# A change to a kernel

A Trainium2 kernel in raw Bass. Each change is traced through the code before it is run; then its result is given, and at the end why.

## The inputs

From the reference program:

~~~python
kernel_name = 'mk_flamingo_gated_d4_seqx_r8_1d4021'
~~~

The reference program's inputs, by name, type and shape:

~~~text
x: float32 [8, 256, 128]
ctx_1024: float32 [8, 256, 128]
mask_BxS2_if0: int32 [8, 256]
g_xattn: float32 [4]
g_ffn: float32 [4]
L0_ffn_ew: float32 [6, 3]
L0_ffn_act_w: float32 [6]
L0_ffn_We: float32 [20, 128, 128]
L0_ffn_be: float32 [20, 128]
L0_ffn_Wq: float32 [6, 128, 128]
L0_ffn_Wk: float32 [6, 128, 128]
L0_ffn_Wv: float32 [6, 128, 128]
L0_ffn_Wo: float32 [6, 128, 128]
L0_ffn_ln_g: float32 [128]
L0_ffn_ln_b: float32 [128]
L1_xattn_ln_gamma: float32 [128]
L1_xattn_ln_beta: float32 [128]
L1_xattn_w_q: float32 [128, 1024]
L1_xattn_w_kv: float32 [128, 2048]
L1_xattn_w_out: float32 [1024, 128]
L1_xattn_b_out: float32 [128]
L1_xattn_gate: float32 [1]
L1_ffn_clip_x: float32 [1]
L1_ffn_clip_down: float32 [1]
L1_ffn_w_gate: float32 [352, 128]
L1_ffn_w_up: float32 [352, 128]
L1_ffn_w_down: float32 [128, 352]
L2_xattn_W: float32 [128, 128]
L2_xattn_b: float32 [128]
L2_ffn_w1: float32 [512, 128]
L2_ffn_b1: float32 [512]
L2_ffn_w2: float32 [128, 512]
L2_ffn_b2: float32 [128]
L3_xattn_Wq: float32 [128, 128]
L3_xattn_bq: float32 [128]
L3_xattn_Wk: float32 [128, 128]
L3_xattn_bk: float32 [128]
L3_xattn_Wv: float32 [128, 128]
L3_xattn_bv: float32 [128]
L3_xattn_Wo: float32 [128, 128]
L3_xattn_bo: float32 [128]
L3_ffn_r1_w: float32 [64, 134]
L3_ffn_r1_b: float32 [64]
L3_ffn_r2_w: float32 [32, 64]
L3_ffn_w_up: float32 [32, 512, 128]
L3_ffn_w_down: float32 [32, 128, 256]
L3_ffn_a_up: float32 [16, 256, 128]
L3_ffn_a_down: float32 [16, 128, 128]
~~~

## The kernel

This version passes the check below. Parts that the changes do not touch are left out, as marked.

~~~python
from contextlib import ExitStack
import numpy as np
import concourse.bass as bass
from concourse import mybir
from concourse.alu_op_type import AluOpType as ALU
F32 = mybir.dt.float32
BF16 = mybir.dt.bfloat16
F32R = mybir.dt.float32r
U32 = mybir.dt.uint32
I32 = mybir.dt.int32
ACT = mybir.ActivationFunctionType
AX = mybir.AxisListType.X
RMAX = bass.bass_isa.ReduceOp.max
ds = bass.ds
P = 128
B, S, D = 8, 256, 128
NT = B * S // P
# ... lines 18 to 21 left out
class Flow:
# ... lines 23 to 34 left out
    def own(self, sem):
        n = self.name
        self.parts_in, self.kept = sem(n + "_parts_in"), sem(n + "_kept")
        self.stk_full, self.stk_hi, self.stk_done = sem(n + "_stk_full"), sem(n + "_stk_hi"), sem(n + "_stk_done")
        self.nmax_full, self.nmax_out = sem(n + "_nmax_full"), sem(n + "_nmax_out")
        self.top_in = [sem(n + "_top_in_first"), sem(n + "_top_in_second")]
        self.slots_in = [sem(f"{n}_slots_in_{k}") for k in range(self.ring)]
# ... lines 42 to 106 left out
def flamingo(nc, T, out):
    with ExitStack() as ctx:
        def sb(name, shape, dt=F32, scope=ctx):
            return scope.enter_context(nc.sbuf_tensor(name, shape, dt))
        sems = {}
        def sem(name):
            if name not in sems:
                sems[name] = ctx.enter_context(nc.semaphore(name))
            return sems[name]
        banks = ctx.enter_context(nc.psum_tensor("bank", [P, 8, 512], F32))
        bank = [banks[:, i, :] for i in range(8)]
        bank16 = [b.bitcast(BF16) for b in bank]
        ident = sb("ident", [P, P])
# ... lines 120 to 128 left out
        V = sb("V", [P, NT * 16 * 32])
# ... lines 130 to 163 left out
        stage_done = sem("stage_done")
        dma_in = sem("dma_in")
        dma_out = sem("dma_out")
        full = {"A": sem("full_act"), "D": sem("full_dve")}
        evac = {"A": sem("evac_act"), "D": sem("evac_dve")}
        ln_ask, ln_answer = sem("ln_ask"), sem("ln_answer")
        dve_chain, act_chain, pool_chain = sem("dve_chain"), sem("act_chain"), sem("pool_chain")
        sm_full, max_done = sem("sm_full"), sem("max_done")
        for L in attentions:
            L.own(sem)
        st_full, exp_done, pv_done, norm_done = sem("st_full"), sem("exp_done"), sem("pv_done"), sem("norm_done")
        ot_free, rt_full = sem("ot_free"), sem("rt_full")
        mean_ask, mean_full = sem("mean_ask"), sem("mean_full")
        class Seat:
# ... lines 178 to 187 left out
            def link(self, ins):
                self.links += 1
                ins.then_inc(self.chain, 1)
                self.eng.wait_ge(self.chain, self.links)
            def barrier(self):
                self.barriers += 1
                self.eng.drain().then_inc(stage_done, 1)
                self.eng.wait_ge(stage_done, 5 * self.barriers)
            def settle(self):
                for who in "AD":
                    if self.emptied[who]:
                        self.eng.wait_ge(evac[who], self.emptied[who])
            def follow(self):
                for who in "AD":
                    past = [c for w, c in self.uses[:-3] if w == who]
                    if past:
                        self.eng.wait_ge(evac[who], past[-1])
# ... lines 205 to 209 left out
            def fill(self, who):
                j = self.next_bank(who)
                if j >= 8:
                    w, c = self.uses[j - 8]
                    self.eng.wait_ge(evac[w], c)
                return j % 8
            def take(self, who, me):
                j = self.next_bank(who)
                if who != me:
                    return None
                self.eng.wait_ge(full[me], self.emptied[me])
                return j % 8
        def rstd_dve(v, var, n, eps, scale):
# ... lines 223 to 225 left out
            d.drain().then_inc(ln_ask, 1)
# ... lines 227 to 236 left out
        def bc(ap, shape):
            return ap.to_broadcast(shape)
# ... lines 239 to 265 left out
        t_full, t_done, u_full, u_done = sem("t_full"), sem("t_done"), sem("u_full"), sem("u_done")
        y_full, y_done = sem("y_full"), sem("y_done")
        wd_in, w_full, w_hi, w_done = sem("wd_in"), sem("w_full"), sem("w_hi"), sem("w_done")
# ... lines 269 to 299 left out
        def flow_pool(g, L, base):
            e = g.eng
            for kind, u, j in L.events():
# ... lines 303 to 320 left out
                elif kind == "S" and L.node:
# ... lines 322 to 326 left out
                    for k in range(2):
# ... lines 328 to 331 left out
                        e.tensor_tensor(lo, node, hi.bitcast(F32), ALU.subtract).then_inc(L.parts_in, 1)
        def flow_pe(p, L, base):
# ... lines 334 to 357 left out
            def mask_a(g):
                if g > Pb + 1:
                    pe.wait_ge(max_done, g - 1)
                for t in range(2):
                    o = t * S + t * P
                    for x in range(2):
                        pe.matmul(bank[L.first(g - Pb) + x][:, o:o + P], identb[:, :], cmask[:, 0, :], start=(t == 0), stop=False,
                                  skip_group_check=True)
            for kind, u, j in L.events():
# ... lines 367 to 369 left out
                if kind == "W":
                    b = turning(kind, u, j)
                    pe.wait_ge(wd_in, 2 * u + 2)
                    for k in range(3):
                        e_ = NODES[u][k][0]
                        w = wd[:, k, :] if k < 2 else Wn[:, 2, u, :]
                        pe.matmul(b[:, k * P:(k + 1) * P], WeT[:, e_, :], w, start=True, stop=True,
                                  skip_group_check=True)
                        last = pe.matmul(b[:, 3 * P + k:3 * P + k + 1], w, beT[:, e_:e_ + 1], start=True, stop=True,
                                         skip_group_check=True)
# ... lines 380 to 489 left out
        def flow_act(a, L, base):
            act = a.eng
            Pb, Ub = base["P"], base["U"]
            place = L.banks()
            for kind, u, j in L.events():
# ... lines 495 to 503 left out
                elif kind == "O":
                    act.wait_ge(pv_done, (Pb + L.pairs * u) // 2 + 2 * (j + 1))
                    act.copy(OT[:].rearrange("p k q -> p (k q)"), bank[4]).then_inc(ot_free, 1)
# ... lines 507 to 540 left out
        def flow_dve(v, L, base):
            d = v.eng
            Pb, Ub = base["P"], base["U"]
            place = L.banks()
            for kind, u, j in L.events():
                g = Pb + L.pairs * u + j
                c, n = u // B, u % B
                if kind == "A":
# ... lines 549 to 551 left out
                    A = banks[:, L.first(j):L.first(j) + 2, :]
# ... lines 553 to 576 left out
                elif kind == "R":
                    q = Ub + L.outs * u + j
                    d.wait_ge(rt_full, q + 1)
                    o = bank[place[kind, u, j]].rearrange("p (t x e) -> p t x e", t=2, e=32)
                    R = Rden[:, :, 0:8].unsqueeze(3)
# ... lines 582 to 586 left out
                    d.tensor_tensor(y.rearrange("p t (x d) -> p t x d", d=L.dh), o[:, :, :, 0:L.dh],
                                    bc(R, [P, 2, 8, L.dh]), ALU.mult).then_inc(norm_done, 1)
                elif kind == "W":
                    b = bank[place[kind, u, j]]
# ... lines 591 to 593 left out
                    for k in range(2):
                        d.scalar_tensor_tensor(out=wst[:, par, k, 1, :], in0=b[:, k * P:(k + 1) * P], scalar=e_[k],
                                               in1=wst[:, par, k, 0, :].bitcast(F32), op0=ALU.mult,
                                               op1=ALU.subtract)
# ... lines 598 to 603 left out
        def setup_sp(s):
            e = s.eng
            e.dma_start(X[:], x_rows).then_inc(dma_in, 16)
            e.dma_start(ident[:], T["c_ident"]).then_inc(dma_in, 16)
            e.dma_start(cmaskf[:], T["c_mask"].rearrange("a p k -> p a k")).then_inc(dma_in, 16)
            e.dma_start(bmean[:], T["c_bmean"]).then_inc(dma_in, 16)
            e.dma_start(gates[:, 0:4], T["g_xattn"].rearrange("(a n) -> a n", a=1).to_broadcast([P, 4])).then_inc(dma_in, 16)
            e.dma_start(gates[:, 4:8], T["g_ffn"].rearrange("(a n) -> a n", a=1).to_broadcast([P, 4])).then_inc(dma_in, 16)
# ... lines 612 to 617 left out
        def setup_dve(v):
            v.eng.wait_ge(dma_in, 16 * v.count("in", N_IN))
            v.link(v.eng.tensor_copy(identb[:], ident[:]))
# ... lines 621 to 628 left out
        def rotate(seat, src, dst, tmp):
            e = seat.eng
            for j in range(2):
# ... lines 632 to 635 left out
                c = bc(rope[:, 0, j, :].unsqueeze(1).unsqueeze(1), sh)
                s = bc(rope[:, 1, j, :].unsqueeze(1).unsqueeze(1), sh)
# ... lines 638 to 641 left out
                e.tensor_tensor(ye, t1, t2, ALU.subtract)
# ... lines 643 to 675 left out
        def l0x_dve(v):
# ... lines 677 to 684 left out
            v.link(d.tensor_tensor(xc, xs, bc(bank[0][:, 0:256].unsqueeze(2), sh), ALU.subtract))
# ... lines 686 to 690 left out
            v.link(d.tensor_tensor(xc, xc, bc(st3[:].unsqueeze(2), sh), ALU.mult))
# ... lines 692 to 715 left out
        def transposes_pe(p, src, who="ADAD"):
            for c, w in enumerate(who):
                p.follow()
                b = p.fill(w)
                for k in range(4):
                    last = p.eng.transpose(bank[b][:, k * P:(k + 1) * P], src(4 * c + k), ident[:, :])
                last.then_inc(full[w], 1)
        def cols_pe(p, weight, srcT, who="ADAD"):
            for c, w in enumerate(who):
                p.follow()
                b = p.fill(w)
                p.eng.matmul(bank[b][0:weight.shape[1], :], weight, srcT[:, c * 512:(c + 1) * 512],
                             start=True, stop=True).then_inc(full[w], 1)
        def rows_pe(p, srcT, weight, who="ADAD"):
            for c, w in enumerate(who):
                p.follow()
                b = p.fill(w)
                for k in range(4):
                    t = 4 * c + k
                    last = p.eng.matmul(bank[b][:, k * P:(k + 1) * P], srcT[:, t * P:(t + 1) * P], weight,
                                        start=True, stop=True, skip_group_check=True)
                last.then_inc(full[w], 1)
        def empty(seat, me, put, who="ADAD"):
            for c, w in enumerate(who):
                b = seat.take(w, me)
                if b is not None:
                    put(c, bank[b][:, :]).then_inc(evac[me], 1)
        def put_plain(seat, me, dst):
            def put(c, b):
                o = dst[:, c * 512:(c + 1) * 512]
                return seat.eng.copy(o, b) if me == "A" else seat.eng.tensor_copy(o, b)
# ... lines 747 to 754 left out
        def put_v(seat, me, L):
            def put(c, b):
                o = v_view(L)[:, 4 * c:4 * c + 4, :, 0:L.dh].rearrange("p t h d -> p (t h) d")
                i = b.rearrange("p (x d) -> p x d", d=L.dh)
                return seat.eng.copy(o, i) if me == "A" else seat.eng.tensor_copy(o, i)
# ... lines 760 to 762 left out
        s1 = ExitStack()
        nodes = sb("nodes", [P, 6, B * S], scope=s1)
        WeT = sb("WeT", [P, 20, D], scope=s1)
        spare = V[:, NT * 8 * 32 + 24 * D:NT * 16 * 32].rearrange("p (a c) -> p a c", c=D)
        WeS, lng = spare[:, 0:6], spare[:, 6:8]
# ... lines 768 to 787 left out
        def row_bc(name, n):
            return T[name].rearrange("(a n) -> a n", a=1).to_broadcast([P, n])
        def l0f_sp(s):
            e = s.eng
            loads = [(WeT[:], T["L0_WeT"]),
# ... lines 793 to 797 left out
                     (ew[:], T["L0_ffn_ew"].rearrange("(a c) k -> a (c k)", a=1).to_broadcast([P, 18])),
# ... lines 799 to 810 left out
        def l0f_pool(g):
# ... lines 812 to 815 left out
            for c in range(6):
                e.tensor_tensor(WeS[:, c], WeS[:, c], bc(ew[:, 3 * c:3 * c + 1], [P, D]), ALU.mult)
                g.link(e.tensor_tensor(Wn[:, 3, c], Wn[:, 3, c], bc(actw[:, c:c + 1], [P, D]), ALU.mult))
# ... lines 819 to 845 left out
        def l0f_dve(v):
# ... lines 847 to 861 left out
            v.link(d.tensor_tensor(Qf[:], Qf[:], bc(lng[:, 0].unsqueeze(1), sh_), ALU.mult))
            v.link(d.tensor_tensor(Qf[:], Qf[:], bc(lng[:, 1].unsqueeze(1), sh_), ALU.add))
# ... lines 864 to 868 left out
        s2 = ExitStack()
# ... lines 870 to 889 left out
        p_full, hi_done, lo_done = sem("p_full"), sem("hi_done"), sem("lo_done")
        vch_full, vch_free = sem("vch_full"), sem("vch_free")
        nm_in, nm_full, nm_free = sem("nm_in"), sem("nm_full"), sem("nm_free")
        l1_sm, l1_max, l1_st, l1_exp, l1_pv = sem("l1_sm"), sem("l1_max"), sem("l1_st"), sem("l1_exp"), sem("l1_pv")
        pair_done, key_sum = sem("pair_done"), sem("key_sum")
        eo_full, eo_copy, et_full, eo_free = sem("eo_full"), sem("eo_copy"), sem("et_full"), sem("eo_free")
        def order1():
            out = [("V", 0, 0), ("V", 0, 1), ("V", 1, 0), ("V", 1, 1)]
            for u in range(-1, UNITS):
                a, b = u + 1 < UNITS, u >= 0
                for j in range(4):
# ... lines 901 to 910 left out
                    if b and j >= 2:
                        out.append(("G", u, j - 2))
                    elif u >= 1 and j == 0:
                        out.append(("G", u - 1, 3))
                    if u >= 2 and u % 2 == 0 and j >= 2:
                        out.append(("E" if j == 2 else "T", u // 2 - 1, 0))
                if a:
                    out.append(("A", u + 1, 3))
                if b:
                    out += [("W", u, 3), ("G", u, 2)]
                if a:
                    out.append(("N", u + 1, 0))
            return out + [("G", UNITS - 1, 3), ("E", B - 1, 0), ("T", B - 1, 0)]
# ... lines 924 to 935 left out
        def l1x_pool(g):
            e = g.eng
            def eye(c):
                return bc(ident[:, c:c + 8].unsqueeze(2), [P, 8, P])
# ... lines 940 to 954 left out
        def l1x_pe(p):
# ... lines 956 to 960 left out
            for kind, u, j in order1():
                g = 4 * u + j
                b, r = u // 2, u % 2
                if kind == "P":
                    if g > 0:
                        pe.wait_ge(lo_done, g)
                    w = slice(((4 * r) + j) * P, ((4 * r) + j + 1) * P)
                    pe.matmul(bank[5][:, 0:S], w_q[:, w], xnT[:, b * S:(b + 1) * S],
                              start=True, stop=True, skip_group_check=True)
                    pe.matmul(bank[5][:, S:2 * S], w_kv[:, w], ctxA[:, b * S:(b + 1) * S],
                              start=True, stop=True, skip_group_check=True).then_inc(p_full, 1)
# ... lines 972 to 981 left out
                elif kind == "A":
# ... lines 983 to 985 left out
                    for t in range(2):
                        for x in range(2):
                            y = qk_hi[64 * x:64 * x + 64, r, j]
                            last = pe.matmul(bank[x][:, t * S:(t + 1) * S], y[:, t * P:(t + 1) * P], y[:, S:2 * S],
                                             start=(t == 0), stop=True, skip_group_check=True)
# ... lines 991 to 999 left out
                elif kind == "B":
# ... lines 1001 to 1005 left out
                    for t in range(2):
                        k = slice(S + t * P, S + (t + 1) * P)
                        for f in range(4):
                            for x in range(2):
                                rs = slice(64 * x, 64 * x + 64)
# ... lines 1011 to 1013 left out
                                last = pe.matmul(bank[2 + x][:, t * S:(t + 1) * S], w, m, start=(t == 0 and f == 0),
                                                 stop=(f == 3), skip_group_check=True)
                    last.then_inc(l1_st, 1)
                elif kind == "W":
# ... lines 1018 to 1023 left out
                    for k in range(2):
                        for x in range(2):
                            pe.matmul(y[64 * x:64 * x + 64, 0:S], Vr[:, u % 8, k, 2 * j + x, :],
                                      Pp[:, g % 4, x, k * S:(k + 1) * S], start=(k == 0), stop=(k == 1),
                                      skip_group_check=True)
                    pe.wait_ge(key_sum, g + 1)
                    for x in range(2):
                        last = pe.matmul(y[64 * x:64 * x + 64, S:2 * S], ones[:, 0:64], Psum[:, g % 2, x, :],
                                         start=True, stop=True, skip_group_check=True)
                    last.then_inc(l1_pv, 1)
                elif kind == "E":
# ... lines 1035 to 1037 left out
                    for c in range(8):
                        last = pe.matmul(bank[6][:, 0:S], w_out[:, c, :], AnT[:, u % 2, c, :], start=(c == 0),
                                         stop=(c == 7), skip_group_check=True)
                    last.then_inc(eo_full, 1)
                elif kind == "T":
                    pe.wait_ge(eo_copy, u + 1)
                    for t in range(2):
                        last = pe.transpose(bank[6][:, S + t * P:S + (t + 1) * P], outT[:, t * P:(t + 1) * P],
                                            ident[:, :])
                    last.then_inc(et_full, 1)
            p.barrier()
        def l1x_act(a):
# ... lines 1050 to 1056 left out
            for kind, u, j in order1():
                g = 4 * u + j
                if kind == "P":
                    act.wait_ge(p_full, g + 1)
                    act.copy(qk_hi[:, u % 2, j, :], bank[5]).then_inc(hi_done, 1)
                elif kind == "V":
                    act.wait_ge(vch_full, 2 * u + j + 1)
                    act.copy(Vr[:, u % 8, j].rearrange("p h d -> p (h d)"), bank[6]).then_inc(vch_free, 1)
# ... lines 1065 to 1070 left out
                elif kind == "E":
                    act.wait_ge(eo_full, u + 1)
                    act.copy(outT[:], bank[6][:, 0:S]).then_inc(eo_copy, 1)
            a.barrier()
        def l1x_dve(v):
# ... lines 1076 to 1083 left out
            v.link(d.tensor_tensor(X[:], X[:], bc(brow[:].unsqueeze(1), [P, NT, D]), ALU.add))
            for kind, u, j in order1():
# ... lines 1086 to 1088 left out
                if kind == "P":
                    d.wait_ge(hi_done, g + 1)
                    d.tensor_tensor(qk_lo[:, r, j, :], bank[5], qk_hi[:, r, j, :].bitcast(F32),
                                    ALU.subtract).then_inc(lo_done, 1)
                elif kind == "A":
# ... lines 1094 to 1097 left out
                    if j == 3:
# ... lines 1099 to 1101 left out
                        top = bc(m.unsqueeze(2), [P, 2, 2, 8])
                        d.tensor_scalar(NMr[:, :, :, 0:8], top, -1.0, None, ALU.mult).then_inc(nm_in, 1)
                        d.wait_ge(nm_in, 3 * u + 1)
                        for x in range(2):
                            d.scalar_tensor_tensor(out=NMr[:, :, x, 8:16], in0=m, scalar=-1.0, in1=NMr[:, :, x, 0:8],
                                                   op0=ALU.mult, op1=ALU.subtract).then_inc(nm_in, 1)
# ... lines 1108 to 1110 left out
                elif kind == "G":
# ... lines 1112 to 1132 left out
        s3 = ExitStack()
# ... lines 1134 to 1156 left out
        all_ask, all_done = sem("all_ask"), sem("all_done")
# ... lines 1158 to 1183 left out
        def round_clip(v, src, dst, tmp, lo, hi):
            d = v.eng
            v.link(d.tensor_scalar(tmp, src, ROUND, ROUND, ALU.add, ALU.subtract))
# ... lines 1187 to 1195 left out
        def everywhere(v, k):
            v.eng.drain().then_inc(all_ask, 1)
            v.eng.wait_ge(all_done, v.count("all"))
        def ffn_dve(v, Q):
# ... lines 1200 to 1202 left out
            top = {"apply_absolute_value": Q.gated}
# ... lines 1204 to 1206 left out
            v.link(d.tensor_reduce(top1[:, 0:1], flat(Qf), AX, ALU.max, **top))
# ... lines 1208 to 1219 left out
            v.link(d.tensor_tensor(W, W, bc(Iw.unsqueeze(2), [fb, 4 * nw, D]), ALU.mult))
# ... lines 1221 to 1227 left out
            if not Q.gated:
                v.link(d.reciprocal(iw1[:, 0], sw1[:, 0]))
                v.link(d.tensor_tensor(b1c[:], b1c[:], iw1[:, 0], ALU.mult))
                v.link(d.tensor_scalar(b1c[:], b1c[:], ROUND, ROUND, ALU.add, ALU.subtract))
# ... lines 1232 to 1235 left out
            for c in range(4):
                for k in range(4):
                    i = 4 * c + k
                    o = hT[0:fb, k, c * 512:(c + 1) * 512]
                    v.take("A", "D")
                    if Q.gated:
                        b = v.take("D", "D")
                        d.wait_ge(evac["A"], v.emptied["A"])
                        d.scalar_tensor_tensor(out=o, in0=bank[b][0:fb, :], scalar=sw1[0:fb, 1, k:k + 1],
                                               in1=gact[0:fb, i % 2, :], op0=ALU.mult,
                                               op1=ALU.mult).then_inc(evac["D"], 1)
                        d.wait_ge(evac["D"], v.emptied["D"])
                    else:
                        d.wait_ge(evac["A"], v.emptied["A"])
                    last = d.tensor_reduce(most[0:fb, i:i + 1], o, AX, ALU.max, **top)
# ... lines 1251 to 1256 left out
            if not Q.gated:
                v.link(d.reciprocal(sw2[:, 1:2], sw2[:, 0:1]))
                v.link(d.tensor_tensor(b2c[:], b2c[:], sw2[:, 1:2], ALU.mult))
                v.link(d.tensor_scalar(b2c[:], b2c[:], ROUND, ROUND, ALU.add, ALU.subtract))
                v.link(d.tensor_tensor(b2c[:], b2c[:], sw2[:, 0:1], ALU.mult))
                v.link(d.tensor_scalar(diag[:, 1], ident[:], b2c[:, 0:1], g, ALU.mult, ALU.mult))
            v.link(d.tensor_scalar(diag[:, 0], ident[:], sw2[:, 0:1], g, ALU.mult, ALU.mult))
# ... lines 1264 to 1272 left out
            if not Q.gated:
                v.link(d.tensor_tensor(X[:], X[:], bc(orow[:, 1].unsqueeze(1), [P, NT, D]), ALU.add))
            v.settle()
            def add_rows(c, b):
                t = O[:, 4 * c:4 * c + 4, :]
                v.link(d.tensor_tensor(t, b.rearrange("p (t c) -> p t c", c=D),
                                       bc(orow[:, 0].unsqueeze(1), [P, 4, D]), ALU.mult))
# ... lines 1280 to 1282 left out
        FFN_T = "ADAD"
        def ffn_put_t(seat, me, Q):
            fb = Q.fb
            cp = seat.eng.copy if me == "A" else seat.eng.tensor_copy
# ... lines 1287 to 1296 left out
        def ffn_pe(p, Q):
# ... lines 1298 to 1303 left out
            for c, w in enumerate(FFN_T):
                b = bank16[p.fill(w)]
# ... lines 1306 to 1315 left out
                last.then_inc(full[w], 1)
            p.settle()
            for c in range(4):
                for k in range(4):
                    for i, w in enumerate("AD" if Q.gated else "A"):
                        b = bank[p.fill(w)]
                        pe.matmul(b[0:fb, :], w1T[:, i, k, 0:fb], xqT[:, c * 512:(c + 1) * 512],
                                  start=True, stop=True).then_inc(full[w], 1)
            p.barrier()
            p.settle()
            b = bank[p.fill("D")]
            for i in range(1 if Q.gated else 2):
                last = pe.matmul(b[:, i * P:(i + 1) * P], ones[:, :], diag[:, i], start=True, stop=True,
                                 skip_group_check=True)
            if Q.gated:
                last = pe.matmul(b[:, P:2 * P], ones[:, :], diag[:, 0], start=True, stop=True,
                                 skip_group_check=True)
            last.then_inc(full["D"], 1)
            for c in range(4):
                b = bank[p.fill("D")]
                for t in range(4):
                    for k in range(4):
                        last = pe.matmul(b[:, t * P:(t + 1) * P], hq[0:fb, k, (4 * c + t) * P:(4 * c + t + 1) * P],
                                         w2T[0:fb, k, :], start=(k == 0), stop=(k == 3), skip_group_check=True)
                last.then_inc(full["D"], 1)
            p.barrier()
        def ffn_act(a, Q):
# ... lines 1343 to 1352 left out
            for c in range(4):
                for k in range(4):
                    i = 4 * c + k
                    b = a.take("A", "A")
                    if Q.gated:
                        if i >= 2:
                            act.wait_ge(evac["D"], a.emptied["D"] - 1)
                        act.activation(gact[0:fb, i % 2, :], bank[b][0:fb, :], ACT.Silu,
                                       scale=sw1[0:fb, 0, k:k + 1]).then_inc(evac["A"], 1)
                        a.take("D", "A")
                    else:
                        act.activation(hT[:, k, c * 512:(c + 1) * 512], bank[b][:, :], ACT.Relu,
                                       scale=sw1[:, 0, k:k + 1], bias=b1c[:, k:k + 1]).then_inc(evac["A"], 1)
            a.barrier()
            for _ in range(5):
                a.take("D", "A")
            a.barrier()
        def x_loads(k):
            if k == 2:
                return [(Kf[:], T["ctx_1024"].rearrange("b (t p) c -> p (b t) c", p=P)),
                        (wx[:, 3], T["L2_WT"]), (bx[:, 3], row_bc("L2_xattn_b", D)),
                        (padi[:], T["mask_BxS2_if0"].unsqueeze(0).to_broadcast([16, B, S])),
                        (L2.rowk[:], T["c_rows"])]
            return ([(ctxT[:], T["ctxT"])] + [(wx[:, i], T[f"L3_W{n}T"]) for i, n in enumerate("qkvo")]
                    + [(bx[:, i], row_bc(f"L3_xattn_b{n}", D)) for i, n in enumerate("qkvo")]
# ... lines 1378 to 1386 left out
        def x_pool(g, k):
            L = attentions[k]
            values_ones(g, L)
            if k == 3:
                g.eng.drain().then_inc(v_blank, 1)
            loaded(g, len(x_loads(k)))
            queries_blank(g, L)
            if k == 2:
                g.link(g.eng.tensor_copy(v_view(L)[:, :, :, 0:L.dh], Kf[:].rearrange("p t (h d) -> p t h d", d=L.dh)))
                g.link(g.eng.tensor_scalar(padr[:], padi[:], 1.0, MASKED, ALU.is_equal, ALU.mult))
# ... lines 1397 to 1428 left out
        ln_ready, v_blank = sem("ln_ready"), sem("v_blank")
        def x_dve(v, k):
# ... lines 1431 to 1434 left out
            if k == 3:
                d.drain().then_inc(ln_ready, 1)
                empty(v, "D", put_plain(v, "D", ocol))
                def biased(dst, i):
                    def put(c, b):
                        n = D // L.dh
                        if i == 2:
                            o = v_view(L)[:, 4 * c:4 * c + 4, :, 0:L.dh]
                            r = bx[:, i].rearrange("p (h d) -> p h d", d=L.dh).unsqueeze(1)
                            return d.tensor_tensor(o, b.rearrange("p (t h d) -> p t h d", t=4, d=L.dh),
                                                   bc(r, [P, 4, n, L.dh]), ALU.add)
                        return d.tensor_tensor(dst[:, 4 * c:4 * c + 4, :], b.rearrange("p (t c) -> p t c", t=4),
                                               bc(bx[:, i].unsqueeze(1), [P, 4, D]), ALU.add)
                    return put
                for i, dst in enumerate((Qf, Kf, V)):
# ... lines 1450 to 1454 left out
            v.link(d.tensor_tensor(X[:], X[:], bc(bx[:, 3].unsqueeze(1), [P, NT, D]), ALU.add))
# ... lines 1456 to 1465 left out
        E, G, CAP, HID = 32, 16, 80, 64
        assert CAP == int(1.25 * B * S / E)
        NTOK = B * S
        s5 = ExitStack()
        st = sb("st", [P, NT, 8], scope=s5)
        stT = sb("stT", [8, NTOK], scope=s5)
        xfT = sb("xfT", [P, NTOK], scope=s5)
        hr = Pt[0:HID, 0:4, :].rearrange("p i c -> p (i c)")
# ... lines 1474 to 1480 stand in the diff
        i8 = sb("i8", [P, NT, 8], U32, scope=s5)
        i2 = sb("i2", [P, 2, NT], scope=s5)
        col = sb("col", [P, 4, NT], scope=s5)
        XG = sb("XG", [P, NT, D + 2], scope=s5)
        vals = sb("vals", [E, 2, CAP], scope=s5)
        idx = sb("idx", [E, CAP], U32, scope=s5)
        slot = sb("slot", [CAP, 2, E], scope=s5)
        sloti = sb("sloti", [CAP, E], U32, scope=s5)
        RING = 8
        xg = sb("xg", [CAP, RING, D + 2], scope=s5)
        xeT = sb("xeT", [P, 2, CAP], scope=s5)
        sil = sb("sil", [P, 2, 3, CAP], scope=s5)
        he = sb("he", [P, 2, 3, CAP], scope=s5)
# ... lines 1494 to 1505 stand in the diff
        m_up_full, m_sil, m_h = sem("m_up_full"), sem("m_sil"), sem("m_h")
        m_y_full, m_rows = sem("m_y_full"), sem("m_rows")
        m_w = [sem(f"m_weights{i}") for i in range(NW)]
        m_g = [sem(f"m_gathered{i}") for i in range(RING)]
# ... lines 1510 to 1515 stand in the diff
            return V[:, 1920 * i:1920 * (i + 1)] if i < WV else Wg[:, i - WV, :]
# ... lines 1517 to 1523 stand in the diff
            for dst, src in moe_loads():
                e.dma_start(dst, src).then_inc(dma_in, 16)
            s.count("in", 6)
            for y in ("s_y_even", "s_y_odd"):
                e.dma_start(T[y][0:2 * NTOK].rearrange("(p r) c -> p (r c)", p=P),
                            T["c_zero"].to_broadcast([P, 2 * NTOK * D // P])).then_inc(m_zero, 16)
            for i in range(5):
                e.dma_start(weights(i), T["L3_experts"][i]).then_inc(m_w[i], 16)
# ... lines 1532 to 1546 stand in the diff
                for b, y in enumerate(("s_y_even", "s_y_odd")):
                    e.dma_start(Yl[:, 4 * c:4 * c + 4, b],
                                T[y][1024 * c:1024 * (c + 1)].rearrange("(t p a) c -> p t a c", p=P, a=2)
                                ).then_inc(m_fin[c], 16)
            for c in range(4):
                e.wait_ge(m_x, c + 1)
                e.dma_start(out.rearrange("b (t p) c -> p (b t) c", p=P)[:, 4 * c:4 * c + 4],
                            X[:, 4 * c:4 * c + 4]).then_inc(dma_out, 16)
            s.count("out", 4)
            s.barrier()
        def moe_pool(g):
            e = g.eng
            g.count("in", 6)
# ... lines 1560 to 1565 stand in the diff
            for k in range(RING):
                gather(k)
            for k in range(E):
                e.wait_ge(m_rows, 2 * k + 2)
                if k >= 2:
                    e.wait_ge(m_put[(k - 2) % 4], 16 * ((k - 2) // 4 + 1))
                e.indirect_dma_start(out=T["s_y_odd" if k % 2 else "s_y_even"],
                                     out_offset=bass.IndirectOffsetOnAxis(ap=dsti[:, k % 4:k % 4 + 1], axis=0),
                                     in_=ye[:, k % 4, :], in_offset=None).then_inc(m_put[k % 4], 16)
                if k + RING < E:
                    gather(k + RING)
            g.barrier()
        def moe_pe(p):
# ... lines 1579 to 1582 left out
            for c, w in enumerate("ADAD"):
                b = bank[p.fill(w)]
                for k in range(4):
                    last = pe.transpose(b[0:7, k * P:(k + 1) * P], st[:, 4 * c + k, 0:7], ident[:, :])
                last.then_inc(full[w], 1)
            p.settle()
            for c in range(4):
                b = bank[p.fill("A")]
                o = slice(c * 512, (c + 1) * 512)
                pe.matmul(b[0:HID, :], r1[:, :], xfT[:, o], start=True, stop=False)
                pe.matmul(b[0:HID, :], r1s[0:7, :], stT[0:7, o], start=False, stop=True).then_inc(full["A"], 1)
            p.settle()
            b = bank[p.fill("D")]
            for t in range(NT):
                last = pe.matmul(b[:, t * E:(t + 1) * E], hr[:, t * P:(t + 1) * P], r2[:, :], start=True,
# ... lines 1598 to 1608 stand in the diff
                last = pe.transpose(b[0:CAP, k * E:(k + 1) * E], vals[:, k, :], ident[0:E, 0:E])
            last.then_inc(full["D"], 1)
            for k in range(3):
                pe.matmul(bank[k], ident[:, :], xfT[:, 512 * k:512 * k + 512], start=True, stop=True)
            p.settle()
            p.barrier()
            def turn(e):
                pe.wait_ge(m_g[e % RING], 16 * (e // RING) + 16)
                if e >= 1:
                    pe.wait_ge(m_xt_free, e)
                pe.transpose(bank[4][:, 0:CAP], xg[:, e % RING, 0:D], ident[0:CAP, 0:CAP]).then_inc(m_xt_full, 1)
            def up(e):
                q, g = e % 2, e // 2
                w = weights(g)
                pe.wait_ge(m_w[g % NW], 16 * (g // NW) + 16)
# ... lines 1624 to 1626 left out
                for k in range(6):
                    o = q * 512 + k * P if k < 2 else 1536 if k == 2 else q * 512 + (k - 1) * P if k < 5 else 1664
                    last = pe.matmul(bank[5 + q][:, k * CAP:(k + 1) * CAP], w[:, o:o + P], xeT[:, q, :], start=True,
                                     stop=True, skip_group_check=True)
                last.then_inc(m_up_full, 1)
            def down(e):
                q = e % 2
                w = weights(e // 2)
# ... lines 1635 to 1637 left out
                for k in range(3):
                    o = 1024 + q * 256 + k * P if k < 2 else 1792
                    last = pe.matmul(bank[2 + q][0:CAP, 0:D], he[:, q, k, :], w[:, o:o + P], start=(k == 0),
                                     stop=(k == 2))
                last.then_inc(m_y_full, 1)
# ... lines 1643 to 1645 left out
            for e in range(E):
                if e + 2 < E:
                    turn(e + 2)
                if e + 1 < E:
# ... lines 1650 to 1652 left out
        def moe_act(a):
# ... lines 1654 to 1660 left out
            for c, w in enumerate("ADAD"):
                b = a.take(w, "A")
                if b is not None:
                    act.copy(stT[0:7, c * 512:(c + 1) * 512], bank[b][0:7, :]).then_inc(evac["A"], 1)
            for c in range(4):
                b = a.take("A", "A")
                act.activation(hr[:, c * 512:(c + 1) * 512], bank[b][0:HID, :], ACT.Gelu).then_inc(evac["A"], 1)
            a.take("D", "A")
# ... lines 1669 to 1678 stand in the diff
            def across(e):
                act.wait_ge(m_xt_full, e + 1)
# ... lines 1681 to 1686 stand in the diff
                    across(e + 1)
                act.wait_ge(m_up_full, e + 1)
                if e >= 2:
# ... lines 1690 to 1695 stand in the diff
            ln_dve(v, X, Qf, 1e-5)
            v.link(d.memset(st[:], 1.0))
            m, var = moments(v, Qf)
            v.link(d.tensor_scalar(st[:, :, 0], m, 0.5, None, ALU.mult))
            v.link(d.tensor_scalar(col[:, 2], var, float(D) / (D - 1), None, ALU.mult))
            v.link(d.tensor_tensor(col[:, 3], st[:, :, 0], st[:, :, 0], ALU.mult))
            v.link(d.tensor_tensor(col[:, 3], col[:, 3], var, ALU.add))
            v.link(d.tensor_scalar(col[:, 3], col[:, 3], float(D), None, ALU.mult))
            d.drain().then_inc(ln_ask, 1)
# ... lines 1705 to 1707 left out
            v.link(d.scalar_tensor_tensor(out=O[:], in0=Qf[:], scalar=-1e-6, in1=O[:], op0=ALU.is_gt, op1=ALU.mult))
# ... lines 1709 to 1722 left out
            for c, w in enumerate("ADAD"):
                b = v.take(w, "D")
                if b is not None:
                    d.tensor_copy(stT[0:7, c * 512:(c + 1) * 512], bank[b][0:7, :]).then_inc(evac["D"], 1)
            for c in range(4):
                v.take("A", "D")
            b = v.take("D", "D")
            lg = bank[b][:, :].rearrange("p (t e) -> p t e", e=E)
            she = [P, NT, E]
            m = col[:, 0]
            v.link(d.tensor_reduce(m, lg, AX, ALU.max))
            d.tensor_tensor(pr[:], lg, bc(m.unsqueeze(2), she), ALU.subtract).then_inc(evac["D"], 1)
            v.settle()
            d.drain().then_inc(ln_ask, 1)
            d.wait_ge(ln_answer, v.count("ln"))
            v.link(d.tensor_reduce(m, pr[:], AX, ALU.add))
            v.link(d.reciprocal(m, m))
            v.link(d.tensor_tensor(pr[:], pr[:], bc(m.unsqueeze(2), she), ALU.mult))
            for t in range(NT):
                last = d.max(t8[:, t, :], pr[:, t, :])
            v.link(last)
            for t in range(NT):
                last = d.max_index(i8[:, t, :], t8[:, t, :], pr[:, t, :])
# ... lines 1746 to 1752 stand in the diff
            v.link(d.tensor_tensor(pr[:], pr[:], hit[:, 0], ALU.mult))
            v.link(d.scalar_tensor_tensor(out=hit[:, 0], in0=hit[:, 0], scalar=-1.0, in1=pr[:],
                                          op0=ALU.add, op1=ALU.add))
            v.link(d.tensor_tensor(m.unsqueeze(2), t8[:, :, 0:1], t8[:, :, 1:2], ALU.add))
            v.link(d.reciprocal(XG[:, :, D:D + 1], m.unsqueeze(2)))
# ... lines 1758 to 1788 stand in the diff
                if e >= 2:
                    d.wait_ge(m_y_full, e - 1)
                b = bank[5 + q][:, 3 * CAP:6 * CAP].rearrange("p (k s) -> p k s", k=3)
                d.tensor_tensor(he[:, q, 0:2], sil[:, q, 0:2], b[:, 0:2], ALU.mult).then_inc(m_h, 1)
                d.scalar_tensor_tensor(out=he[:, q, 2], in0=sil[:, q, 2], scalar=0.05, in1=b[:, 2],
                                       op0=ALU.mult, op1=ALU.mult).then_inc(m_h, 1)
            def back(e):
                u, x = e % 4, e % RING
# ... lines 1797 to 1802 stand in the diff
                d.tensor_scalar(ye[:, u, :], bank[2 + e % 2][0:CAP, 0:D], xg[:, x, D:D + 1], slot[:, 0, e:e + 1],
                                ALU.mult, ALU.mult).then_inc(m_rows, 1)
            front(0)
            for e in range(E):
# ... lines 1807 to 1812 stand in the diff
                d.wait_ge(m_fin[c], 32)
                two = Yl[:, 4 * c:4 * c + 4]
                v.link(d.tensor_tensor(two[:, :, 0], two[:, :, 0], two[:, :, 1], ALU.add))
                v.link(d.tensor_tensor(y, two[:, :, 0, 0], two[:, :, 0, 1], ALU.add))
                d.scalar_tensor_tensor(out=x, in0=y, scalar=g, in1=x, op0=ALU.mult, op1=ALU.add).then_inc(m_x, 1)
            v.barrier()
        def finish_sp(s):
            s.eng.wait_ge(dma_out, 16 * s.count("out", 0))
# ... lines 1821 to 1888 left out
def constants():
# ... lines 1890 to 1897 left out
    return {"c_rows": rows, "c_zero": np.zeros((1, 2 * B * S * D // P), np.float32), "c_iota": np.arange(B * S, dtype=np.float32)[None, :], "c_ident": np.eye(P, dtype=np.float32), "c_mask": mask, "c_bmean": bmean, "c_rope": rope}
def kernel(**inputs):
# ... lines 1900 to 1921 left out
    laid["L3_experts"] = _np.ascontiguousarray(
        _np.concatenate([up_, down_, laid["L3_ffn_a_up"].transpose(0, 2, 1), laid["L3_ffn_a_down"].transpose(0, 2, 1)], 2))
    laid.update(constants())
    arrays, T = {}, {}
    for name, a in laid.items():
        arrays[f"in_{name}"] = a
        T[name] = nc.dram_tensor(f"in_{name}", a.shape, _mybir.dt.from_np(a.dtype), kind="ExternalInput").ap()
    T["s_heads"] = nc.dram_tensor("s_heads", (B, 16, S, 8), F32, kind="Internal").ap()
# ... lines 1930 to 1935 stand in the diff
    return r.results[0]["x_out"]
~~~

## The check

Each version is built for the chip and then run in the instruction-level simulator with its race detector on. The run must end, and the outputs must be finite and agree with the reference within bounds. A version can fail by a data race, a semaphore race, a deadlock, NaN or inf, wrong values, a read of memory that it has not written, or a refusal by the build. The simulator fills memory that was never written with NaN and refuses most reads of bytes that still belong to an earlier tile. The race detector takes semaphore waits and drains, with what follows from them, as order. Queue order serves between TensorE's matmuls and transposes, except in the row-tile case below; on another engine it does not order a compute instruction's write after an earlier compute instruction's read, whatever the distance. It also counts as data races, when nothing orders them, two engines on one PSUM bank and 32-partition quadrant, reads included; two matmuls from different row tiles of one tiling mode into one bank and quadrant; and two Pool instructions in which different Q7 cores both read or both write the same 16 partitions, the cores being counted from each operand's start partition. A wait on an engine's compute instruction covers its earlier compute instructions. Most reads of SBUF or PSUM bytes last written under another tensor's name are refused, padding included.

## Change 1, to the kernel above

~~~diff
--- before.py
+++ after.py
@@ -1474,7 +1474,7 @@
         r1 = sb("r1", [P, HID], scope=s5)
         r1s = sb("r1s", [8, HID], scope=s5)
         r2 = sb("r2", [HID, E], scope=s5)
-        iotaE = sb("iotaE", [P, E], scope=s5)
+        iotaE = sb("iotaE", [P, 4 * CAP + 1], scope=s5)
         pr = sb("pr", [P, NT, E], scope=s5)
         hit = sb("hit", [P, 2, NT, E], scope=s5)
         t8 = sb("t8", [P, NT, 8], scope=s5)
@@ -1494,12 +1494,18 @@
         ye = sb("ye", [CAP, 4, D], scope=s5)
         dsti = sb("dsti", [CAP, 4], U32, scope=s5)
         rowS = sb("rowS", [CAP, E], scope=s5)
-        live = sb("live", [CAP, E], scope=s5)
+        spare = sb("spare", [CAP, E], scope=s5)
+        best = sb("best", [P, CAP], scope=s5)
+        besti = sb("besti", [P, CAP], U32, scope=s5)
+        token = sb("token", [P, CAP], scope=s5)
+        cand = sb("cand", [E, 2, 4 * CAP], scope=s5)
+        tokB = sb("tokB", [CAP, 8, 4 * CAP], scope=s5)
+        same = sb("same", [CAP, 2, 4 * CAP], scope=s5)
+        found = sb("found", [CAP, E], scope=s5)
         dump = sb("dump", [CAP, 1], scope=s5)
         NW, WV = 9, 4
         Wg = sb("Wg", [P, NW - WV, 1920], scope=s5)
-        with ExitStack() as s6:
-            sc = sb("sc", [E, 2, NTOK], scope=s6)
+        sc = sb("sc", [P, 2, 512], scope=s5)
         Yl = V[:].rearrange("p (t a b c) -> p t a b c", t=NT, a=2, b=2)
         s5.close()
         m_xt_full, m_xt_free = sem("m_xt_full"), sem("m_xt_free")
@@ -1510,6 +1516,9 @@
         m_put = [sem(f"m_put{i}") for i in range(4)]
         m_fin = [sem(f"m_final{i}") for i in range(4)]
         m_zero, m_x = sem("m_zero"), sem("m_x")
+        m_best, m_cand, m_token = sem("m_best"), sem("m_cand"), sem("m_token")
+        m_tok = [sem(f"m_tokens{i}") for i in range(8)]
+        m_same, m_found, m_index, m_row = sem("m_same"), sem("m_found"), sem("m_index"), sem("m_row")
         xg_out = sem("xg_out")
         def weights(g):
             i = g % NW
@@ -1517,7 +1526,7 @@
         def moe_loads():
             return [(r1[:], T["L3_r1T"][0:D]), (r1s[0:6], T["L3_r1T"][D:D + 6]),
                     (r1s[6:7], T["L3_ffn_r1_b"].rearrange("(a n) -> a n", a=1)), (r2[:], T["L3_r2T"]),
-                    (iotaE[:], T["c_iota"][:, 0:E].to_broadcast([P, E])),
+                    (iotaE[:], T["c_iota"][:, 0:4 * CAP + 1].to_broadcast([P, 4 * CAP + 1])),
                     (dump[:], T["c_iota"][:, 0:CAP].rearrange("a n -> n a"))]
         def moe_sp(s):
             e = s.eng
@@ -1532,15 +1541,30 @@
             s.barrier()
             s.barrier()
             e.dma_start(T["s_rows"].rearrange("(t p) c -> p t c", p=P), XG[:]).then_inc(xg_out, 16)
+            e.wait_ge(xg_out, 16)
+            e.wait_ge(m_best, 1)
+            for c in range(4):
+                e.dma_start(cand[:, 0, CAP * c:CAP * c + CAP], best[32 * c:32 * c + 32]).then_inc(m_cand, 16)
+            e.wait_ge(m_best, 2)
+            for c in range(4):
+                e.dma_start(T["s_cand"][:, CAP * c:CAP * c + CAP], token[32 * c:32 * c + 32]).then_inc(m_token, 16)
+            e.wait_ge(m_token, 64)
+            def tokens(k):
+                e.dma_start(tokB[:, k % 8], T["s_cand"][k:k + 1].to_broadcast([CAP, 4 * CAP])).then_inc(m_tok[k % 8], 16)
+            for k in range(8):
+                tokens(k)
             for i in range(5, NW):
                 e.dma_start(weights(i), T["L3_experts"][i]).then_inc(m_w[i], 16)
-            e.wait_ge(xg_out, 16)
             e.wait_ge(m_zero, 32)
             s.barrier()
             s.barrier()
-            for i in range(NW, G):
-                e.wait_ge(m_y_full, 2 * (i - NW + 1))
-                e.dma_start(weights(i), T["L3_experts"][i]).then_inc(m_w[i % NW], 16)
+            for k in range(8, E):
+                e.wait_ge(m_same, k - 7)
+                tokens(k)
+                if k >= 12 and k % 2 == 0 and k // 2 - 6 < G - NW:
+                    i = k // 2 - 6 + NW
+                    e.wait_ge(m_y_full, 2 * (i - NW + 1))
+                    e.dma_start(weights(i), T["L3_experts"][i]).then_inc(m_w[i % NW], 16)
             for u in range(4):
                 e.wait_ge(m_put[u], 16 * (E // 4))
             for c in range(4):
@@ -1560,6 +1584,7 @@
             for _ in range(4):
                 g.barrier()
             def gather(k):
+                e.wait_ge(m_index, k + 1)
                 e.indirect_dma_start(out=xg[:, k % RING, :], out_offset=None, in_=T["s_rows"],
                                      in_offset=bass.IndirectOffsetOnAxis(ap=sloti[:, k:k + 1], axis=0)
                                      ).then_inc(m_g[k % RING], 16)
@@ -1598,11 +1623,12 @@
                                  stop=True, skip_group_check=True)
             last.then_inc(full["D"], 1)
             p.barrier()
-            for c, w in enumerate("ADAD"):
-                b = bank[p.fill(w)]
+            b = bank[p.fill("D")]
+            for c in range(4):
                 for k in range(4):
-                    last = pe.transpose(b[0:E, k * P:(k + 1) * P], hit[:, 0, 4 * c + k, :], ident[:, :])
-                last.then_inc(full[w], 1)
+                    last = pe.matmul(b[E * c:E * c + E, k * P:(k + 1) * P], hit[:, 0, 4 * c + k, :], ident[:, :],
+                                     start=True, stop=True, skip_group_check=True)
+            last.then_inc(full["D"], 1)
             p.barrier()
             b = bank[p.fill("D")]
             for k in range(2):
@@ -1669,10 +1695,7 @@
             act.wait_ge(ln_ask, a.count("ln"))
             act.activation(pr[:], pr[:], ACT.Exp).then_inc(ln_answer, 1)
             a.barrier()
-            for c, w in enumerate("ADAD"):
-                b = a.take(w, "A")
-                if b is not None:
-                    act.copy(sc[:, 0, c * 512:(c + 1) * 512], bank[b][0:E, :]).then_inc(evac["A"], 1)
+            a.take("D", "A")
             a.barrier()
             a.take("D", "A")
             a.barrier()
@@ -1681,6 +1704,11 @@
                 if e >= 2:
                     act.wait_ge(m_up_full, e - 1)
                 act.copy(xeT[:, e % 2, :], bank[4][:, 0:CAP]).then_inc(m_xt_free, 1)
+            def find(e):
+                act.wait_ge(m_same, e + 1)
+                act.activation(same[:, e % 2], same[:, e % 2], ACT.Copy, accum_out=found[:, e:e + 1]).then_inc(m_found, 1)
+            for e in range(RING + 1):
+                find(e)
             across(0)
             for e in range(E):
                 if e + 1 < E:
@@ -1690,6 +1718,8 @@
                     act.wait_ge(m_h, 2 * e - 2)
                 act.activation(sil[:, e % 2], bank[5 + e % 2][:, 0:3 * CAP].rearrange("p (k s) -> p k s", k=3),
                                ACT.Silu).then_inc(m_sil, 1)
+                if e + RING + 1 < E:
+                    find(e + RING + 1)
             a.barrier()
         def moe_dve(v):
             d = v.eng
@@ -1746,7 +1776,7 @@
             v.link(last)
             v.link(d.tensor_copy(i2[:], i8[:, :, 0:2].rearrange("p t a -> p a t")))
             for k in range(2):
-                last = d.tensor_tensor(hit[:, k], bc(iotaE[:].unsqueeze(1), she),
+                last = d.tensor_tensor(hit[:, k], bc(iotaE[:, 0:E].unsqueeze(1), she),
                                        bc(i2[:, k].unsqueeze(2), she), ALU.is_equal)
             v.link(last)
             v.link(d.tensor_tensor(hit[:, 0], hit[:, 0], hit[:, 1], ALU.add))
@@ -1758,31 +1788,55 @@
             d.tensor_copy(XG[:, :, D + 1:D + 2], i2[:, 0].unsqueeze(2))
             v.link(d.tensor_copy(XG[:, :, 0:D], Qf[:]))
             v.barrier()
-            for c, w in enumerate("ADAD"):
-                b = v.take(w, "D")
-                if b is not None:
-                    d.tensor_copy(sc[:, 0, c * 512:(c + 1) * 512], bank[b][0:E, :]).then_inc(evac["D"], 1)
+            b = v.take("D", "D")
+            d.tensor_copy(sc[:, 0], bank[b][:, :]).then_inc(evac["D"], 1)
             v.settle()
-            for k in range(CAP // 8):
-                o = slice(8 * k, 8 * k + 8)
-                a_, b_ = sc[:, k % 2, :], sc[:, 1 - k % 2, :]
-                v.link(d.max(vals[:, 0, o], a_))
-                v.link(d.max_index(idx[:, o], vals[:, 0, o], a_))
-                if k < CAP // 8 - 1:
-                    v.link(d.match_replace(b_, vals[:, 0, o], a_, -3.0e38))
+            def top(values, places, lists):
+                for k in range(CAP // 8):
+                    o = slice(8 * k, 8 * k + 8)
+                    a_, b_ = lists[:, k % 2, :], lists[:, 1 - k % 2, :]
+                    v.link(d.max(values[:, o], a_))
+                    last = d.max_index(places[:, o], values[:, o], a_)
+                    if k < CAP // 8 - 1:
+                        last = d.match_replace(b_, values[:, o], a_, -3.0e38)
+                    v.link(last)
+            top(best, besti, sc)
+            d.drain().then_inc(m_best, 1)
+            v.link(d.tensor_copy(token[:], besti[:]))
+            for c in range(1, 4):
+                o = slice(E * c, E * c + E)
+                last = d.tensor_scalar(token[o], token[o], 512.0 * c, None, ALU.add)
+            v.link(last)
+            d.drain().then_inc(m_best, 1)
+            d.wait_ge(m_cand, 64)
+            top(vals[:, 0], idx, cand)
             v.link(d.tensor_scalar(vals[:, 0], vals[:, 0], 0.0, None, ALU.max))
+            v.link(d.tensor_scalar(cand[:, 0, 0:CAP], vals[:, 0], 0.0, None, ALU.is_gt))
             v.link(d.tensor_copy(vals[:, 1], idx[:]))
+            v.link(d.scalar_tensor_tensor(out=vals[:, 1], in0=vals[:, 1], scalar=1.0, in1=cand[:, 0, 0:CAP], op0=ALU.add,
+                                          op1=ALU.mult))
             v.barrier()
             b = v.take("D", "D")
             v.link(d.tensor_copy(slot[:], bank[b][0:CAP, 0:2 * E].rearrange("p (a e) -> p a e", a=2)))
-            d.tensor_copy(sloti[:], slot[:, 1]).then_inc(evac["D"], 1)
             v.link(d.tensor_scalar(dump[:], dump[:], 2.0, float(2 * NTOK), ALU.mult, ALU.add))
-            d.tensor_scalar(live[:], slot[:, 0], 0.0, None, ALU.is_gt)
-            v.link(d.tensor_scalar(rowS[:], slot[:, 1], 2.0, dump[:], ALU.mult, ALU.subtract))
-            v.link(d.tensor_tensor(rowS[:], rowS[:], live[:], ALU.mult))
-            v.link(d.tensor_scalar(rowS[:], rowS[:], dump[:], None, ALU.add))
+            d.tensor_scalar(spare[:], slot[:, 0], 0.0, dump[:], ALU.is_le, ALU.mult).then_inc(evac["D"], 1)
             v.settle()
             v.barrier()
+            def look(e):
+                d.wait_ge(m_tok[e % 8], 16 * (e // 8) + 16)
+                if e >= 2:
+                    d.wait_ge(m_found, e - 1)
+                d.scalar_tensor_tensor(out=same[:, e % 2], in0=iotaE[0:CAP, 1:4 * CAP + 1], scalar=slot[:, 1, e:e + 1],
+                                       in1=tokB[:, e % 8], op0=ALU.is_equal, op1=ALU.mult).then_inc(m_same, 1)
+            def place(e):
+                d.wait_ge(m_found, e + 1)
+                d.tensor_copy(sloti[:, e:e + 1], found[:, e:e + 1]).then_inc(m_index, 1)
+                d.scalar_tensor_tensor(out=rowS[:, e:e + 1], in0=found[:, e:e + 1], scalar=2.0, in1=spare[:, e:e + 1],
+                                       op0=ALU.mult, op1=ALU.add).then_inc(m_row, 1)
+            look(0)
+            for e in range(RING):
+                look(e + 1)
+                place(e)
             def front(e):
                 q = e % 2
                 d.wait_ge(m_sil, e + 1)
@@ -1797,6 +1851,7 @@
                 d.wait_ge(m_g[x], 16 * (e // RING) + 16)
                 if e >= 4:
                     d.wait_ge(m_put[u], 16 * (e // 4))
+                d.wait_ge(m_row, e + 1)
                 d.scalar_tensor_tensor(out=dsti[:, u:u + 1], in0=xg[:, x, D + 1:D + 2], scalar=iotaE[0:CAP, e:e + 1],
                                        in1=rowS[:, e:e + 1], op0=ALU.not_equal, op1=ALU.add).then_inc(m_rows, 1)
                 d.wait_ge(m_y_full, e + 1)
@@ -1807,6 +1862,10 @@
                 if e + 1 < E:
                     front(e + 1)
                 back(e)
+                if e + RING < E:
+                    if e + RING + 1 < E:
+                        look(e + RING + 1)
+                    place(e + RING)
             g = gates[:, 7:8]
             for c in range(4):
                 x, y = X[:, 4 * c:4 * c + 4], O[:, 4 * c:4 * c + 4]
@@ -1930,6 +1989,7 @@
     T["s_rows"] = nc.dram_tensor("s_rows", (B * S, D + 2), F32, kind="Internal").ap()
     for y in ("s_y_even", "s_y_odd"):
         T[y] = nc.dram_tensor(y, (2 * B * S + 2 * 80, D), F32, kind="Internal").ap()
+    T["s_cand"] = nc.dram_tensor("s_cand", (32, 4 * 80), F32, kind="Internal").ap()
     out = nc.dram_tensor("x_out", (B, S, D), F32, kind="ExternalOutput").ap()
     flamingo(nc, T, out)
     r = _run(nc, [arrays], core_ids=[0])
~~~

### Trace

1. The diff, hunk by hunk.
 - `iotaE` widens to 321 columns.
 - `live` becomes `spare`. New tensors are `best`, `besti`, `token`, `cand`, `tokB`, `same`, `found`. `sc` becomes `[P, 2, 512]` in `s5`.
 - New semaphores: `m_best`, `m_cand`, `m_token`, `m_tok[8]`, `m_same`, `m_found`, `m_index`, `m_row`.
 - The load of `iotaE` follows its width.
 - SP moves candidates through `cand` and `s_cand`, then broadcasts rows into `tokB`, with the late weight loads interleaved.
 - Pool's `gather` waits on `m_index`.
 - PE puts `hit` on four quadrants of one bank by matmuls with `ident`, using one fill instead of four.
 - ACT takes that bank without work, then gains `find`.
 - DVE gains `top`, `look` and `place`, and `back` waits on `m_row`.
 - `s_cand` is a new DRAM tensor of `[32, 320]`.

2. Space. `sc` was 16384 bytes per partition. The new set is 4096 for `sc`, 1156 for the growth of `iotaE`, 960 for `best`, `besti` and `token`, 2560 for `cand`, 10240 for `tokB`, 2560 for `same` and 128 for `found`, in all 21700. Growth is 5316 bytes; the total cannot be formed from the printed lines.

3. The `hit` matmuls. The output `b[E * c:E * c + E, ...]` starts at partition 0, 32, 64 or 96, K is 128 and M is 32. Does a `start=True` on one quadrant harm another? The Trainium skill's PSUM page bounds the zero region to a bank and the written quadrants, and no sum stays open here. The row tile is the same for all, so the four column tiles raise no row-tile conflict. `sc` row 32c+e, column 128k+q is then token 512c+128k+q for expert e. The layout agrees with `token[o] + 512.0 * c`.

4. Bank rotation. The stage now uses three fills fewer before the `vals` transposes. Can their bank be one of 0 to 2, which `pe.matmul(bank[k], ident...)` then writes while DVE reads? That depends on how many fills came before, in lines left out; the question stays undecided and carries little weight.

5. `top` on DVE. At k=0, `a_` is half 0 and `b_` half 1; `max` is linked, then `max_index` and `match_replace` read it. `v.link(last)` waits on the replace, which covers the index before it. At k=1 the halves swap, and half 0 was last read by covered instructions. At k=9 no replace runs and `last` is the `max_index`. This closes.

6. Candidates. `best` is finished before `d.drain().then_inc(m_best, 1)`, and SP waits for 1. Four DMAs raise `m_cand` by 64, DVE waits for all 64, so the shared semaphore gives no partial reading. `token` follows at 2, and `m_token` at 64 precedes any `tokens(k)`, so `s_cand` is written before it is read. `vals[:, 1]` ends as position plus 1, or 0 for a dead place. A dead place matches no entry of 1 to 320, `found` is 0 and `spare` supplies the dump row. The values agree with the earlier meaning.

7. SP's late loop. For k=8 the wait is `m_same` 1, which is `look(0)`, the last reader of slot 0. For k=12, i=9 and the wait is `m_y_full` 2; for k=24, i=15 and the wait is 14; for k=31 the wait is `m_same` 24. All seven weight loads 9 to 15 are issued. `look(13)` comes after `back(4)`, well past `m_y_full` 2, so SP does not by itself block the chain.

8. First trips of `look`, `find`, `place`. DVE issues `look(0)`, then for e=0 to 7 `look(e + 1)` and `place(e)`. That is looks 0 to 8, so `m_same` reaches 9. ACT runs `for e in range(RING + 1): find(e)`, finds 0 to 8, the last waiting for `m_same` 9. `look(2)` waits for `m_found` 1 and `place(7)` for `m_found` 8. These all meet. `m_index` reaches 8, the first eight gathers go, and `turn(0)` can run.

9. The main loop, trip 0. Does ACT's `find(9)` meet its wait in time? ACT in trip 0 does `across(1)`, waits for `m_up_full` 1, issues `sil` for expert 0 with `m_sil` to 1, and then, as `0 + RING + 1 < E`, calls `find(9)`. That begins with `act.wait_ge(m_same, e + 1)`, so `m_same` must be 10. It stands at 9.
 The tenth increment is `look(9)`. On DVE it stands in trip 0 after `front(e + 1)` and `back(e)`: `front(0)` has run on `m_sil` 1, and next is `front(1)`, which begins `d.wait_ge(m_sil, e + 1)`, that is 2.

10. Who raises `m_sil` to 2? Only the `sil` activation of ACT's trip 1, which lies behind `find(9)` on ACT. DVE stands at `front(1)` and cannot reach `look(9)`; ACT stands at `find(9)` and cannot reach the second `sil`. `look` is called nowhere else for 9, and `m_sil` is raised on that line alone in the printed code. Each engine takes its own stream in order; the Trainium skill's PSUM page calls the ScalarE and VectorE queues strict FIFO, and a wait blocks what follows it. The cycle therefore closes on every schedule.

11. Could another engine free it? PE needs `m_h` for its `down`, which `front(0)` supplies for expert 0; `m_y_full` 1 may arrive, yet `front(1)` comes before `back(0)`. Pool waits on `m_rows`, SP on `m_same` or `m_y_full`. None of them raises `m_same` or `m_sil`.

12. Remaining places. `evac["D"]` now rides on the `spare` operation, after the linked copy out of the bank. `tokB` and `same` reuse is guarded by `m_same` and `m_found`. `dsti` waits for `m_row`.

13. Weighing. The bank question of step 4 and the space of step 2 are only possible. The wait cycle between `find(9)` and `front(1)` needs no particular timing and is met at the first expert. The forecast is a run that stops with ACT waiting for `m_same` 10 and DVE for `m_sil` 2.

Verdict before the run: it deadlocks (chance of passing: 3 in 100).

### Result

The version deadlocked.

~~~text
DeadlockException: Deadlock detected!
simulate(): machine quiescent with 11 timeline(s) still parked — deadlock:
  Core 0: ACT waits for DVE, DVE waits for ACT.
  Core 0: ACT is stuck at I-22432 (Activation, kernel.py:1709): m_same (Sem249) is 9 and must be >= 10. DVE I-6736 (TensorScalarPtr, kernel.py:1829) would add 1, but comes 6 instructions after I-6727, where DVE is stuck; 22 more instructions would add to it.
  Core 0: DVE is stuck at I-6727 (TensorTensor, kernel.py:1846): m_sil (Sem207) is 1 and must be >= 2. ACT I-22437 (Activation, kernel.py:1719) would add 1, but comes 3 instructions after I-22432, where ACT is stuck; 30 more instructions would add to it.
  Core 0: PL is stuck at I-2453 (RegisterMove, just before kernel.py:1597): m_rows (Sem210) is 0 and must be >= 2. DVE I-6731 (TensorScalarPtr, kernel.py:1855) would add 1, but comes 3 instructions after I-6727, where DVE is stuck; 63 more instructions would add to it.
  Core 0: PE is stuck at I-19359 (Matmult, kernel.py:1645): m_xt_free (Sem205) is 2 and must be >= 
~~~

## Trying a fix

Steps 9 and 10 found it. ACT I-22432 is `find(9)`, parked with `m_same` at 9 of 10; DVE I-6727 is in `front(1)`, with `m_sil` at 1 of 2. The trip's `find` must come one trip later. The PE line is cut before its number.

~~~diff
--- before.py
+++ after.py
@@ -1719,6 +1719,6 @@
                 act.activation(sil[:, e % 2], bank[5 + e % 2][:, 0:3 * CAP].rearrange("p (k s) -> p k s", k=3),
                                ACT.Silu).then_inc(m_sil, 1)
-                if e + RING + 1 < E:
-                    find(e + RING + 1)
+                if e >= 1 and e + RING < E:
+                    find(e + RING)
             a.barrier()
         def moe_dve(v):
~~~

In ACT's trip e, `find(e + RING)` now needs the `look` of DVE's trip e - 1, whose `front(e)` the `sil` just issued releases. Trips 1 to 23 supply finds 9 to 31, so the counts stay whole, and `place(e + RING)` waits only for ACT's same trip. Remaining risks are faults hidden so far: the bank rotation of step 4, values, or a PE wait in left-out lines. They lower the odds moderately. Chance of passing: 85 in 100.

The patched version passed the check.

The pass confirms that the wait cycle is gone and that no fault the simulator detects was behind it; the patched version was not run on a chip. The patch cures. It gives up one trip of lead for `find`. The forecast's "waits only for ACT's same trip" fails for trip 0: `place(8)` needs the prologue's `find(8)`. Issuing DVE's `look` before `front(e + 1)` is another place to mend, untested.

## Why change 1 failed

The rule comes from the code: a `find` may stand on ACT only behind the `sil` that DVE needs before it issues the matching `look`. Before the change the token indices were complete ahead of the expert loop, behind barriers, so no such request crossed it. A chip would hang too: the Trainium skill's hang guide lists an unsatisfiable set of waits as a cause.

The trace in hindsight. Steps 9 and 10 decided it, on the counts of step 8, and they hold. Step 4 (bank rotation) rested on left-out lines, and step 2 could form no space total; the build reached the simulator, so space is settled there. The patched version leaves the fills of step 4 as the change made them, and it passed, which settles that doubt for the simulator only. Step 11's Pool wait on `m_rows` is confirmed by the message; SP's wait is not in the printed part.

To carry over. When a change weaves a helper's request and answer into two engines' existing loops, count, from the first trip on, whether a wait on one engine needs an increment that the other can issue only after something that the waiting engine issues behind that wait.
